# A change to a kernel

A Trainium2 kernel in Tile for eight cores. Each change is traced through the code before it is run; then its result is given, and at the end why.

## The inputs

From the reference program:

~~~python
kernel_name = 'mk_flamingo_gated_d2_seqx_r8_593f73'
~~~

The reference program's inputs, by name, type and shape, before any split over the cores:

~~~text
x: bfloat16 [16, 128, 128]
ctx_1024: bfloat16 [16, 77, 128]
fside_BxS2_0: bfloat16 [16, 77]
g_xattn: bfloat16 [2]
g_ffn: bfloat16 [2]
L0_xattn_W_out: bfloat16 [128, 128]
L0_xattn_b_out: bfloat16 [128]
L0_ffn_expert_sel: bfloat16 [16, 128]
L0_ffn_keys: bfloat16 [16, 128, 32]
L0_ffn_values: bfloat16 [16, 32, 128]
L0_ffn_route_scale: bfloat16 [1]
L1_xattn_Wq: bfloat16 [128, 1024]
L1_xattn_Wk: bfloat16 [128, 1024]
L1_xattn_Wv: bfloat16 [128, 1024]
L1_xattn_Wo: bfloat16 [1024, 128]
L1_ffn_Wg: bfloat16 [8, 128]
L1_ffn_W1: bfloat16 [8, 128, 512]
L1_ffn_b1: bfloat16 [8, 512]
L1_ffn_W2: bfloat16 [8, 512, 128]
L1_ffn_b2: bfloat16 [8, 128]
~~~

## The kernel

This version passes the check below. Lines that stand in the diff are not repeated here, as marked.

~~~python
import numpy as np
import concourse.bass as bass
from concourse import mybir
from concourse.libnrt import (
    PhysicalAddress,
    get_dma_mask_from_physical,
    logical_to_physical_core_id,
)
F16 = mybir.dt.float16
B16 = mybir.dt.bfloat16
F32 = mybir.dt.float32
ACT = mybir.ActivationFunctionType
ALU = mybir.AluOpType
AX = mybir.AxisListType
ENG = mybir.EngineType
NQ = 128
S2 = 77
D = 128
NB = 2
H = 16
HD = 64
E1 = 16
E2 = 8
HID = 512
CAP = 538.0
EPS = 1e-5
SHARD = ("core_a", "core_b", "hbm")
def input_shard_spec():
    return {
        "x": (SHARD, None, None),
        "ctx_1024": (SHARD, None, None),
        "fside_BxS2_0": (SHARD, None),
    }
def kernel(tc, ins, outs):
    nc = tc.nc
    mm = nc.tensor.matmul
    tr = nc.tensor.transpose
    V_ = nc.vector
    A_ = nc.scalar
    P_ = nc.gpsimd
    h16 = lambda a: np.ascontiguousarray(a).astype(np.float16)
    eye = np.eye(128, dtype=np.float32)
    cen = eye - 1.0 / 128
    upper = np.triu(np.ones((128, 128), np.float32), 1)
    ones = np.ones((128, 128), np.float32)
    cst_d = nc.inline_tensor(h16(np.concatenate([eye, cen, ones], axis=1)), name="cst")
    hsel_np = np.zeros((128, H, S2), np.float32)
    for h in range(H):
        hsel_np[h, h, :] = -1.0
    ex_np = np.zeros((128, 4, 128), np.float32)
    for c in range(4):
        for p in range(128):
            ex_np[c * 4 + p // 32, c, p] = 1.0
    cst2_d = nc.inline_tensor(
        h16(np.concatenate([upper, ex_np.reshape(128, -1), hsel_np.reshape(128, -1)], axis=1)), name="cst2"
    )
    low_np = np.zeros((8, 8, 128), np.float32)
    for p in range(8):
        low_np[p, :p, :] = 1.0
    low_d = nc.inline_tensor(h16(low_np), name="lowranks")
    with (
        tc.sbuf_pool(name="w", bufs=1) as W,
        tc.sbuf_pool(name="h", bufs=16) as HP,
        tc.psum_pool(name="ps", bufs=2) as PS,
        tc.manual_schedule(
            engines={ENG.PE, ENG.Activation, ENG.DVE, ENG.Pool, ENG.SP}
        ),
    ):
        def psum(shape, tag, dtype=F32):
            return PS.tile(shape, dtype, name="ps" + tag, tag=tag)
        cnt_ = [0]
        def sb(shape, dtype=F16, name=None):
            cnt_[0] += 1
            return W.tile(shape, dtype, name=name or f"t{cnt_[0]}")
        ctx = sb([S2, NB, D], B16, "ctx")
        x0 = sb([NQ, NB, D], B16, "x0")
        cst = sb([128, 384], F16, "cst")
        wout = sb([D, D], B16, "wout")
        g5 = sb([1, 5], B16, "g5")
        bout = sb([1, D], B16, "bout")
        wq = sb([D, H * HD], B16, "wq")
        wk = sb([D, H * HD], B16, "wk")
        wv = sb([D, H * HD], B16, "wv")
        sel = sb([E1, D], B16, "sel")
        keys = sb([D, E1, 32], B16, "keys")
        vals = sb([128, 4, D], B16, "vals")
        wo = sb([128, 8, D], B16, "wo")
# ... lines 88 to 94 stand in the diff
        w2 = sb([128, E2, 4, D], B16, "w2")
        w1p = sb([D, E2, HID], F16, "w1p")
        nc.sync.dma_start(out=ctx[:], in_=ins["ctx_1024"].rearrange("b k d -> k b d"))
        A_.dma_start(out=cst[:], in_=cst_d[:, :])
        nc.sync.dma_start(out=x0[:], in_=ins["x"].rearrange("b q d -> q b d"))
        A_.dma_start(out=wout[:], in_=ins["L0_xattn_W_out"][:, :])
        A_.preload_act_table_set("natural_log_exp_and_others")
        P_.dma_start(out=g5[:, 0:2], in_=ins["g_xattn"][None, :])
        P_.dma_start(out=bout[:], in_=ins["L0_xattn_b_out"][None, :])
        P_.dma_start(out=g5[:, 2:4], in_=ins["g_ffn"][None, :])
        P_.dma_start(out=g5[:, 4:5], in_=ins["L0_ffn_route_scale"][None, :])
        nc.sync.dma_start(out=wq[:], in_=ins["L1_xattn_Wq"][:, :])
        nc.sync.dma_start(out=wk[:], in_=ins["L1_xattn_Wk"][:, :])
        nc.sync.dma_start(out=sel[:], in_=ins["L0_ffn_expert_sel"][:, :])
        nc.sync.dma_start(out=keys[:], in_=ins["L0_ffn_keys"].rearrange("e d h -> d e h"))
        nc.sync.dma_start(out=cst2[:], in_=cst2_d[:, :])
        nc.sync.dma_start(
            out=vals[:],
            in_=ins["L0_ffn_values"].rearrange("e h d -> (e h) d").rearrange("(c p) d -> p c d", p=128),
        )
        nc.sync.dma_start(out=wv[:], in_=ins["L1_xattn_Wv"][:, :])
        nc.sync.dma_start(out=wo[:], in_=ins["L1_xattn_Wo"].rearrange("(c p) d -> p c d", p=128))
        I, C, ON = (cst[:, i * 128 : (i + 1) * 128] for i in range(3))
        U = cst2[:, 0:128]
        ex = cst2[:, 128:640].rearrange("p (c m) -> p c m", c=4)
        hsel = cst2[:, 640:].rearrange("p (h k) -> p h k", h=H)
        cnts = sb([8, E1], F16, "cnts")
        mycnt = sb([1, E1], F16, "mycnt")
        gath = [sb([NQ, 8, D], B16, f"gath{b}") for b in range(NB)]
        xo = [sb([NQ, D], B16, f"xo{b}") for b in range(NB)]
        cw = sb([S2, NB, D + 1], F16, "cw")
# ... lines 126 to 171 stand in the diff
        def rstd_act(mv, rs):
# ... lines 173 to 253 stand in the diff
        x1 = sb([NQ, NB, D], F32, "x1")
        def x1_out(dst, b):
# ... lines 256 to 302 stand in the diff
        for b in range(NB):
            V_.scalar_tensor_tensor(
                out=wselp[:, b, 0:E1], in0=lg_ps[:, b, 0], scalar=top[:, b, 3:4], in1=pr[:, b], op0=ALU.is_ge, op1=ALU.mult
            )
        wt_ps2 = psum([128, NB, NQ], "T", F16)
        for b in range(NB):
            tr(wt_ps2[:, b], wselp[:, b], I)
        wselT = sb([128, NB, NQ], F16)
# ... lines 311 to 338 stand in the diff
        rs2 = sb([NQ, NB], F32)
        f_ps = [None, None]
        def x2_out(dst, b):
            V_.scalar_tensor_tensor(
                out=dst[:, b], in0=f_ps[b][:], scalar=fsc[:, b : b + 1], in1=x1[:, b], op0=ALU.mult, op1=ALU.add
            )
        def ffn0_values(b):
            f_ps[b] = psum([NQ, D], "T")
            for c in range(4):
                mm(f_ps[b][:], lhsT=hw[b][:, c], rhs=vals[:, c, :], start=(c == 0), stop=(c == 3))
        x2T = [sb([128, 128]) for b in range(NB)]
        x2n = [sb([NQ, D]) for b in range(NB)]
        x2nT = [sb([128, 128]) for b in range(NB)]
        mTp = [sb([128, NQ]) for b in range(NB)]
        mh = [sb([NQ, H], F32) for b in range(NB)]
        PT = [sb([S2, H, NQ]) for b in range(NB)]
        cx = [sb([NQ, H, HD]) for b in range(NB)]
# ... lines 356 to 361 stand in the diff
            copy(eng, dst, ps[:])
        SG = ((0, 6), (6, 6), (12, 4))
        s_t = {}
        def smax_mm(b, i, tag="A"):
            h0, n = SG[i]
            ps = psum([NQ, 6, S2], tag)
            mm(ps[:, 0:n], lhsT=x2T[b][:], rhs=G4[:, h0 : h0 + n, b, :], start=True, stop=True)
            s_t[b, i] = ps
        def smax(b, i):
            h0, n = SG[i]
            V_.tensor_reduce(out=mh[b][:, h0 : h0 + n], in_=s_t[b, i][:, 0:n], axis=AX.X, op=ALU.max)
        def mscale(b):
            V_.tensor_scalar(out=mpad[b][:, 0:H], in0=mh[b][:], scalar1=rs2[:, b : b + 1], scalar2=None, op0=ALU.mult)
        st_t = {}
        def st_g(b, g):
            ps = psum([S2, 4, NQ], "B")
            st_t[b, g] = ps
            for j in range(4):
                h = g * 4 + j
                mm(ps[:, j], lhsT=G4[:, h, b, :], rhs=x2nT[b][:], start=True, stop=False)
                mm(ps[:, j], lhsT=hsel[:, h, :], rhs=mTp[b][:], start=False, stop=True)
        def st_exp(b, g):
            A_.activation(PT[b][:, g * 4 : g * 4 + 4], st_t[b, g][:], ACT.Exp, scale=HD ** -0.5)
        pv_t = {}
        def pv_mm(b, g):
            ps = psum([NQ, 4, HD + 1], "O")
            pv_t[b, g] = ps
            for j in range(4):
                h = g * 4 + j
                mm(ps[:, j], lhsT=PT[b][:, h, :], rhs=V[:, b, h, :], start=True, stop=True)
        def pv_norm(b, g):
            ps = pv_t[b, g]
            hs = slice(g * 4, g * 4 + 4)
            V_.reciprocal(rd[b][:, hs], ps[:, :, HD])
            V_.tensor_tensor(
                out=cx[b][:, hs],
                in0=ps[:, :, 0:HD],
                in1=rd[b][:, hs].unsqueeze(2).to_broadcast([NQ, 4, HD]),
                op=ALU.mult,
            )
        def cx_tr(b, g, eng, tag="A"):
            ps = psum([128, 2, NQ], tag, F16)
            cxf = cx[b][:].rearrange("p h d -> p (h d)")
            for j in range(2):
                c = g * 2 + j
                tr(ps[:, j], cxf[:, c * 128 : (c + 1) * 128], I)
            copy(eng, cxT[b][:, g * 2 : g * 2 + 2], ps[:])
        def attn_out(b):
            ps = psum([NQ, D], "T")
            for c in range(8):
                mm(ps[:], lhsT=cxT[b][:, c, :], rhs=wo[:, c, :], start=(c == 0), stop=(c == 7))
# ... lines 413 to 492 stand in the diff
            es = slice(q * 2, q * 2 + 2)
            nc.sync.dma_start(out=w1[:, es], in_=ins["L1_ffn_W1"][es].rearrange("e d h -> d e h"))
            nc.sync.dma_start(
                out=w1b[:, es], in_=ins["L1_ffn_W1"][es, 0:1, :].rearrange("e o h -> o e h").to_broadcast([D, 2, HID])
            )
        for q in range(2):
            es = slice(q * 4, q * 4 + 4)
# ... lines 500 to 524 stand in the diff
            V_.tensor_scalar(
# ... lines 526 to 613 stand in the diff
            V_.reciprocal(ro[:], om[:])
            ee = sb([NQ, NB, E2], F32)
            es_ = sb([NQ, NB], F32)
            V_.scalar_tensor_tensor(out=ee[:], in0=th[:], scalar=1.0, in1=ro[:], op0=ALU.add, op1=ALU.mult)
            V_.tensor_reduce(out=es_[:], in_=ee[:], axis=AX.X, op=ALU.add)
# ... lines 619 to 628 stand in the diff
                if b == 1:
                    mm(pf, lhsT=ON, rhs=mk[:, 0].rearrange("p k e -> p (k e)"), start=False, stop=False)
                mm(pf, lhsT=lowm[:], rhs=cnts[:], start=False, stop=False)
                mm(pf_ps[:, b, 1], lhsT=ON[0:8, :], rhs=cnts[:, 0:E2], start=False, stop=True)
            wm = sb([NQ, NB, 2, E2], F32)
            V_.scalar_tensor_tensor(
# ... lines 635 to 659 stand in the diff
                    if rank != 0:
                        cc.remote_dma(
                            gath[b][:, rank],
                            xo[b][:],
                            remote_sem=cc.sems[1 + b],
                            pid=PhysicalAddress.from_phys(phys).pnc,
                            routing_id=arm.pa.rid,
                            dma_engine_mask=get_dma_mask_from_physical(arm.pa.phys, phys),
                        )
                    else:
                        total = 0
                        for r in range(1, 8):
                            total += bin(get_dma_mask_from_physical(_phys_of(arm, r), arm.pa.phys)).count("1")
                        cc.wait_inc(cc.sems[1 + b], total, acquire=[gath[b][:]])
# ... lines 674 to 684 stand in the diff
    return logical_to_physical_core_id(base + rank, arm.node_id_4, trn_type="TRN2")
~~~

## The check

Each version is built for the chip and then run in the instruction-level simulator with its race detector on. The run must end, and the outputs must be finite and agree with the reference within bounds. A version can fail by a data race, a semaphore race, a deadlock, NaN or inf, wrong values, a read of memory that it has not written, or a refusal by the build. The simulator fills memory that was never written with NaN and refuses most reads of bytes that still belong to an earlier tile. Tile gives a tile its slot at its first write; tiles of one tag take their slots in the order in which the code first writes them, while other ready work may be reordered; a deadlock over slots is found when the kernel is built.

## Change 1, to the kernel above

~~~diff
--- before.py
+++ after.py
@@ -88,7 +88,7 @@
         cst2 = sb([128, 128 + 512 + H * S2], F16, "cst2")
         fs = sb([S2, NB], B16, "fs")
         wg = sb([E2, D], B16, "wg")
-        b2 = sb([128, D], B16, "b2")
+        b2 = sb([128, E2 * D], B16, "b2")
         lowm = sb([8, 128], F16, "lowm")
         w1 = sb([D, E2, HID], B16, "w1")
         w1b = sb([D, E2, HID], B16, "w1b")
@@ -126,46 +126,22 @@
         V = sb([S2, NB, H, HD + 1], F16, "V")
         wselp = sb([NQ, NB, 128], F16, "wselp")
         mpad = [sb([NQ, 128], F16, f"mpad{b}") for b in range(NB)]
-        cwb = [sb([NQ, 128], F16, f"cwb{b}") for b in range(NB)]
         x3n = [sb([NQ, D], F16, f"x3n{b}") for b in range(NB)]
-        x3f = [sb([NQ, D], F32, f"x3f{b}") for b in range(NB)]
         epsb = sb([128, 1], F32, "epsb")
         half = sb([128, 1], F32, "half")
         V_.memset(epsb[:], EPS)
         V_.memset(half[:], -0.5)
         V_.memset(cw[:, :, D : D + 1], 1.0)
+        neg1 = sb([128, 4], F32, "neg1")
+        V_.memset(neg1[:], -1.0)
         P_.dma_start(out=fs[:], in_=ins["fside_BxS2_0"].rearrange("b k -> k b"), allow_slow_non_contiguous=True)
         P_.dma_start(out=wg[:], in_=ins["L1_ffn_Wg"][:, :])
-        P_.memset(V[:, :, :, HD : HD + 1], 1.0)
-        P_.memset(wselp[:], 0.0)
-        for b in range(NB):
-            P_.memset(mpad[b][:], 0.0)
-            P_.memset(cwb[b][:], 0.0)
-            P_.memset(x3n[b][:, 0:1], 1.0)
-            P_.memset(x3f[b][:, 0:1], 1.0)
-        P_.memset(b2[:], 0.0)
-        P_.dma_start(out=b2[0:E2], in_=ins["L1_ffn_b2"][:, :])
-        for b in range(NB):
-            P_.memset(gath[b][:], 0.0)
-        ctxT = sb([D, NB, S2], F16, "ctxT")
-        ct_ps = psum([D, NB, S2], "A")
-        for b in range(NB):
-            mm(ct_ps[:, b], lhsT=ctx[:, b, :], rhs=I[0:S2, 0:S2], start=True, stop=True)
-        V_.tensor_copy(ctxT[:], ct_ps[:])
-        x0T = sb([128, NB, 128], F16, "x0T")
-        xt_ps = psum([128, NB, 128], "T")
-        for b in range(NB):
-            mm(xt_ps[:, b], lhsT=x0[:, b], rhs=I, start=True, stop=True)
-        ccT = sb([D, NB, S2], F16, "ccT")
-        cc_ps = psum([D, NB, S2], "A")
-        mm(cc_ps[:], lhsT=C, rhs=ctxT[:], start=True, stop=True)
-        A_.copy(ccT[:], cc_ps[:])
-        V_.tensor_copy(x0T[:], xt_ps[:])
-        woutT = sb([D, D], F16, "woutT")
-        wt_ps = psum([D, D], "B")
-        mm(wt_ps[:], lhsT=wout[:], rhs=I, start=True, stop=True)
-        A_.copy(woutT[:], wt_ps[:])
-        def stats(xs, tag, dst, ln_on_act=True):
+        def copy(eng, dst, src):
+            if eng is A_:
+                A_.copy(dst, src)
+            else:
+                V_.tensor_copy(dst, src)
+        def stats(xs, dst):
             st = sb([NQ, 6], F32)
             V_.bn_stats(st[:], xs)
             V_.bn_aggr(dst, st[:])
@@ -173,81 +149,123 @@
             ln = sb(list(rs.shape), F32)
             A_.activation(ln[:], mv, ACT.Ln, bias=epsb[:])
             A_.activation(rs, ln[:], ACT.Exp, scale=-0.5)
-        mv0 = sb([NQ, NB, 2], F32)
-        rs0 = sb([NQ, NB], F32)
-        for b in range(NB):
-            stats(x0[:, b], "0", mv0[:, b])
-        rstd_act(mv0[:, :, 1], rs0[:])
-        rss = sb([NQ, NB], F32)
-        V_.tensor_scalar(out=rss[:], in0=rs0[:], scalar1=D ** -0.5, scalar2=None, op0=ALU.mult)
-        s_ps = psum([NQ, NB, S2], "T")
-        for b in range(NB):
-            mm(s_ps[:, b], lhsT=x0T[:, b], rhs=ccT[:, b], start=True, stop=True)
-        mx = sb([NQ, NB], F32)
-        V_.tensor_reduce(out=mx[:], in_=s_ps[:], axis=AX.X, op=ALU.max)
-        nb = sb([NQ, NB], F32)
-        V_.scalar_tensor_tensor(out=nb[:], in0=mx[:], scalar=-1.0, in1=rss[:], op0=ALU.mult, op1=ALU.mult)
-        g_ps = psum([128, 5], "A")
-        mm(g_ps[:], lhsT=ON[0:1, :], rhs=g5[:], start=True, stop=True)
-        gt = sb([128, 5], F32)
-        ge = sb([128, 4], F32)
-        A_.activation(ge[:], g_ps[:, 0:4], ACT.Exp, scale=2.0)
-        p0 = sb([NQ, NB, S2], F16)
-        for b in range(NB):
-            A_.activation(p0[:, b], s_ps[:, b], ACT.Exp, bias=nb[:, b : b + 1], scale=rss[:, b : b + 1])
-        V_.tensor_scalar(out=ge[:], in0=ge[:], scalar1=1.0, scalar2=None, op0=ALU.add)
-        V_.reciprocal(gt[:, 0:4], ge[:])
-        V_.tensor_scalar(out=gt[:, 0:4], in0=gt[:, 0:4], scalar1=-2.0, scalar2=1.0, op0=ALU.mult, op1=ALU.add)
-        GX0, GX1, GF0, GF1, RG = (gt[:, i : i + 1] for i in range(5))
-        cw_ps = psum([S2, NB, D], "B")
-        for b in range(NB):
-            mm(cw_ps[:, b], lhsT=ctxT[:, b], rhs=woutT[:], start=True, stop=False)
-            mm(cw_ps[:, b], lhsT=ON[0:1, 0:S2], rhs=bout[:], start=False, stop=True)
-        V_.tensor_scalar(out=cw[:, :, 0:D], in0=cw_ps[:], scalar1=GX0[0:S2], scalar2=None, op0=ALU.mult)
-        pt_ps = psum([S2, NB, NQ], "T", F16)
-        for b in range(NB):
-            tr(pt_ps[:, b], p0[:, b], I)
-        pT = sb([S2, NB, NQ], F16)
-        V_.tensor_copy(pT[:], pt_ps[:])
-        V_.tensor_tensor(out=gt[:, 4:5], in0=g_ps[:, 4:5], in1=gt[:, 2:3], op=ALU.mult)
-        o_ps = psum([NQ, NB, D + 1], "T")
-        for b in range(NB):
-            mm(o_ps[:, b], lhsT=pT[:, b], rhs=cw[:, b], start=True, stop=True)
         wqT = sb([128, 8, D], F16, "wqT")
         KT = sb([128, 8, NB * S2], F16, "KT")
         G = sb([D, H, NB * S2], F16, "G")
         G4 = G[:].rearrange("p h (b k) -> p h b k", b=NB)
+        ctxT = sb([D, NB, S2], F16, "ctxT")
         ctxTf = ctxT[:].rearrange("p b k -> p (b k)")
-        def copy(eng, dst, src):
-            if eng is A_:
-                A_.copy(dst, src)
-            else:
-                V_.tensor_copy(dst, src)
-        def pre_wq(g, tag, eng):
-            ps = psum([128, 4, D], tag)
+        fs32 = sb([S2, NB], F32)
+        pre = {}
+        def wq_mm(g, tag):
+            ps = pre["wq", g] = psum([128, 4, D], tag)
             for j in range(4):
                 c = g * 4 + j
                 mm(ps[:, j], lhsT=wq[:, c * 128 : (c + 1) * 128], rhs=C, start=True, stop=True)
-            copy(eng, wqT[:, g * 4 : g * 4 + 4], ps[:])
-        def pre_k(c0, n, tag, eng):
-            ps = psum([128, 3, NB * S2], tag)
+        def wq_cp(g, eng):
+            copy(eng, wqT[:, g * 4 : g * 4 + 4], pre["wq", g][:])
+        CG = ((0, 3), (3, 3), (6, 2))
+        def k_mm(i, tag):
+            c0, n = CG[i]
+            ps = pre["k", i] = psum([128, 3, NB * S2], tag)
             for j in range(n):
                 c = c0 + j
                 mm(ps[:, j], lhsT=wk[:, c * 128 : (c + 1) * 128], rhs=ctxTf, start=True, stop=True)
-            copy(eng, KT[:, c0 : c0 + n], ps[:, 0:n])
-        def pre_g(par, c0, n, tag, eng):
+        def k_cp(i, eng):
+            c0, n = CG[i]
+            copy(eng, KT[:, c0 : c0 + n], pre["k", i][:, 0:n])
+        def g_mm(par, i, tag):
+            c0, n = CG[i]
             r = slice(par * 64, par * 64 + 64)
-            ps = psum([128, 3, NB * S2], tag)
+            ps = pre["g", par, i] = psum([128, 3, NB * S2], tag)
             for j in range(n):
                 c = c0 + j
                 mm(ps[:, j], lhsT=wqT[r, c, :], rhs=KT[r, c, :], start=True, stop=True)
-            copy(eng, G[:].rearrange("p (c t) k -> p t c k", t=2)[:, par, c0 : c0 + n], ps[:, 0:n])
-        def pre_v(b, g, tag):
-            ps = psum([S2, 8, HD], tag)
+        def g_cp(par, i, eng):
+            c0, n = CG[i]
+            copy(eng, G[:].rearrange("p (c t) k -> p t c k", t=2)[:, par, c0 : c0 + n], pre["g", par, i][:, 0:n])
+        def v_mm(b, g, tag):
+            ps = pre["v", b, g] = psum([S2, 8, HD], tag)
             mm(ps[:].rearrange("p h d -> p (h d)"), lhsT=ctxT[:, b], rhs=wv[:, g * 512 : (g + 1) * 512], start=True, stop=True)
-            A_.activation(V[:, b, g * 8 : g * 8 + 8, 0:HD], ps[:], ACT.Copy, scale=fs32[:, b : b + 1])
-        pre_wq(0, "A", A_)
-        pre_wq(1, "B", A_)
+        def v_cp(b, g):
+            A_.activation(V[:, b, g * 8 : g * 8 + 8, 0:HD], pre["v", b, g][:], ACT.Copy, scale=fs32[:, b : b + 1])
+        ct_ps = psum([D, NB, S2], "A")
+        for b in range(NB):
+            mm(ct_ps[:, b], lhsT=ctx[:, b, :], rhs=I[0:S2, 0:S2], start=True, stop=True)
+        V_.tensor_copy(ctxT[:], ct_ps[:])
+        x0T = sb([128, NB, 128], F16, "x0T")
+        xt_ps = psum([128, NB, 128], "T")
+        for b in range(NB):
+            mm(xt_ps[:, b], lhsT=x0[:, b], rhs=I, start=True, stop=True)
+        A_.copy(x0T[:], xt_ps[:])
+        ccT = sb([D, NB, S2], F16, "ccT")
+        cc_ps = psum([D, NB, S2], "A")
+        mm(cc_ps[:], lhsT=C, rhs=ctxT[:], start=True, stop=True)
+        A_.copy(ccT[:], cc_ps[:])
+        woutT = sb([D, D], F16, "woutT")
+        wt_ps = psum([D, D], "B")
+        mm(wt_ps[:], lhsT=wout[:], rhs=I, start=True, stop=True)
+        mv0 = sb([NQ, NB, 2], F32)
+        rs0 = sb([NQ, NB], F32)
+        for b in range(NB):
+            stats(x0[:, b], mv0[:, b])
+        s_ps = psum([NQ, NB, S2], "T")
+        for b in range(NB):
+            mm(s_ps[:, b], lhsT=x0T[:, b], rhs=ccT[:, b], start=True, stop=True)
+        rstd_act(mv0[:, :, 1], rs0[:])
+        g_ps = psum([128, 5], "B")
+        mm(g_ps[:], lhsT=ON[0:1, :], rhs=g5[:], start=True, stop=True)
+        gt = sb([128, 5], F32)
+        ge = sb([128, 4], F32)
+        g4 = sb([128, 1], F32)
+        A_.activation(ge[:], g_ps[:, 0:4], ACT.Exp, scale=2.0)
+        A_.copy(woutT[:], wt_ps[:])
+        A_.copy(g4[:], g_ps[:, 4:5])
+        mx = sb([NQ, NB], F32)
+        V_.tensor_reduce(out=mx[:], in_=s_ps[:], axis=AX.X, op=ALU.max)
+        rss = sb([NQ, NB], F32)
+        V_.tensor_scalar(out=rss[:], in0=rs0[:], scalar1=D ** -0.5, scalar2=None, op0=ALU.mult)
+        nb = sb([NQ, NB], F32)
+        V_.scalar_tensor_tensor(out=nb[:], in0=mx[:], scalar=-1.0, in1=rss[:], op0=ALU.mult, op1=ALU.mult)
+        wq_mm(0, "O")
+        wq_cp(0, V_)
+        cw_ps = psum([S2, NB, D], "A")
+        for b in range(NB):
+            mm(cw_ps[:, b], lhsT=ctxT[:, b], rhs=woutT[:], start=True, stop=False)
+            mm(cw_ps[:, b], lhsT=ON[0:1, 0:S2], rhs=bout[:], start=False, stop=True)
+        wq_mm(1, "O")
+        k_mm(0, "A")
+        k_mm(1, "B")
+        p0 = sb([NQ, NB, S2], F16)
+        for b in range(NB):
+            A_.activation(p0[:, b], s_ps[:, b], ACT.Exp, bias=nb[:, b : b + 1], scale=rss[:, b : b + 1])
+        P_.tensor_scalar(out=ge[:], in0=ge[:], scalar1=1.0, scalar2=None, op0=ALU.add)
+        P_.tensor_tensor(out=ge[:], in0=ge[:], in1=neg1[:], op=ALU.pow)
+        P_.tensor_scalar(out=gt[:, 0:4], in0=ge[:], scalar1=-2.0, scalar2=1.0, op0=ALU.mult, op1=ALU.add)
+        P_.tensor_tensor(out=gt[:, 4:5], in0=g4[:], in1=gt[:, 2:3], op=ALU.mult)
+        GX0, GX1, GF0, GF1, RG = (gt[:, i : i + 1] for i in range(5))
+        P_.memset(wselp[:], 0.0)
+        P_.memset(V[:, :, :, HD : HD + 1], 1.0)
+        for b in range(NB):
+            P_.memset(mpad[b][:], 0.0)
+            P_.memset(x3n[b][:, 0:1], 1.0)
+        P_.tensor_copy(fs32[:], fs[:])
+        P_.memset(b2[:], 0.0)
+        P_.dma_start(out=b2[0:1], in_=ins["L1_ffn_b2"].rearrange("e d -> (e d)")[None, :])
+        for b in range(NB):
+            P_.memset(gath[b][:], 0.0)
+        pt_ps = psum([S2, NB, NQ], "T", F16)
+        for b in range(NB):
+            tr(pt_ps[:, b], p0[:, b], I)
+        pT = sb([S2, NB, NQ], F16)
+        V_.tensor_copy(pT[:], pt_ps[:])
+        A_.activation(cw[:, :, 0:D], cw_ps[:], ACT.Copy, scale=GX0[0:S2])
+        wq_cp(1, A_)
+        k_cp(0, A_)
+        k_cp(1, V_)
+        o_ps = psum([NQ, NB, D + 1], "T")
+        for b in range(NB):
+            mm(o_ps[:, b], lhsT=pT[:, b], rhs=cw[:, b], start=True, stop=True)
         rc = sb([NQ, NB], F32)
         V_.reciprocal(rc[:], o_ps[:, :, D])
         x1b = sb([NQ, NB, D], F16, "x1b")
@@ -256,47 +274,54 @@
             V_.scalar_tensor_tensor(
                 out=dst[:, b], in0=o_ps[:, b, 0:D], scalar=rc[:, b : b + 1], in1=x0[:, b], op0=ALU.mult, op1=ALU.add
             )
-        for b in range(NB):
-            x1_out(x1b, b)
-        x1t_ps = psum([128, NB, 128], "T", F16)
-        for b in range(NB):
-            tr(x1t_ps[:, b], x1b[:, b], I)
-        x1T = sb([128, NB, 128], F16, "x1T")
-        mv1 = sb([NQ, NB, 2], F32)
-        rs1 = sb([NQ, NB], F32)
-        x1_out(x1, 0)
-        A_.copy(x1T[:], x1t_ps[:])
-        stats(x1[:, 0], "1", mv1[:, 0])
-        x1_out(x1, 1)
-        stats(x1[:, 1], "1", mv1[:, 1])
+        k_mm(2, "B")
+        k_cp(2, A_)
         selT = sb([D, 2, E1], F16)
         sl_ps = psum([D, E1], "A")
         mm(sl_ps[:], lhsT=sel[:], rhs=I[0:E1, 0:E1], start=True, stop=True)
         A_.copy(selT[:, 0], sl_ps[:])
         A_.mul(selT[:, 1], sl_ps[:], -1.0)
         keyC = sb([D, 512], F16)
-        kc_ps = psum([D, 512], "B")
+        kc_ps = psum([D, 512], "O")
         mm(kc_ps[:], lhsT=C, rhs=keys[:].rearrange("p e h -> p (e h)"), start=True, stop=True)
+        for b in range(NB):
+            x1_out(x1b, b)
+        x1t_ps = psum([128, NB, 128], "T", F16)
+        for b in range(NB):
+            tr(x1t_ps[:, b], x1b[:, b], I)
+        x1T = sb([128, NB, 128], F16, "x1T")
+        A_.copy(x1T[:], x1t_ps[:])
+        mv1 = sb([NQ, NB, 2], F32)
+        rs1 = sb([NQ, NB], F32)
+        for b in range(NB):
+            stats(x1b[:, b], mv1[:, b])
         selC = sb([D, 2, E1], F16)
         sc_ps = psum([D, 2, E1], "A")
         mm(sc_ps[:], lhsT=C, rhs=selT[:], start=True, stop=True)
         A_.copy(selC[:], sc_ps[:])
-        A_.copy(keyC[:], kc_ps[:])
-        lg_ps = psum([NQ, NB, 2, E1], "T")
+        lg_ps = psum([NQ, NB, 2, E1], "B")
         for b in range(NB):
             mm(lg_ps[:, b], lhsT=x1T[:, b], rhs=selC[:], start=True, stop=True)
         rstd_act(mv1[:, :, 1], rs1[:])
         pe = sb([NQ, NB, E1], F32)
         top = sb([NQ, NB, 8], F32)
         for b in range(NB):
+            V_.max(top[:, b], lg_ps[:, b, 0])
+        for b in range(NB):
             A_.activation(pe[:, b], lg_ps[:, b, 1], ACT.Exp, scale=rs1[:, b : b + 1])
-            V_.max(top[:, b], lg_ps[:, b, 0])
+        for b in range(NB):
+            x1_out(x1, b)
+        A_.copy(keyC[:], kc_ps[:])
         hr = [sb([128, 4, NQ], F16) for b in range(NB)]
+        h_ps = []
         for b in range(NB):
             ps = psum([128, 4, NQ], "O")
+            h_ps.append(ps)
             for c in range(4):
                 mm(ps[:, c], lhsT=keyC[:, c * 128 : (c + 1) * 128], rhs=x1T[:, b], start=True, stop=True)
             A_.activation(hr[b][:], ps[:], ACT.Relu)
+        g_mm(0, 0, "A")
+        g_mm(1, 0, "A")
         V_.tensor_scalar(out=pe[:], in0=pe[:], scalar1=1.0, scalar2=None, op0=ALU.add)
         pr = sb([NQ, NB, E1], F32)
         V_.reciprocal(pr[:], pe[:])
@@ -311,28 +336,22 @@
         sm = sb([NQ, NB], F32)
         V_.tensor_reduce(out=sm[:], in_=wselp[:, :, 0:E1], axis=AX.X, op=ALU.add)
         V_.tensor_copy(wselT[:], wt_ps2[:])
-        pre_k(0, 3, "A", A_)
-        pre_k(3, 3, "B", A_)
-        pre_k(6, 2, "A", A_)
         V_.tensor_scalar(out=sm[:], in0=sm[:], scalar1=1e-9, scalar2=None, op0=ALU.max)
         rsm = sb([NQ, NB], F32)
         V_.reciprocal(rsm[:], sm[:])
         fsc = sb([NQ, NB], F32)
         V_.scalar_tensor_tensor(out=fsc[:], in0=rsm[:], scalar=RG, in1=rs1[:], op0=ALU.mult, op1=ALU.mult)
-        fs32 = sb([S2, NB], F32)
-        V_.tensor_copy(fs32[:], fs[:])
+        g_cp(0, 0, A_)
+        g_cp(1, 0, A_)
         hw = [sb([128, 4, NQ], F16) for b in range(NB)]
         for b in range(NB):
             ps = psum([128, 4, NQ], "O")
             for c in range(4):
                 mm(ps[:, c], lhsT=ex[:, c, :], rhs=wselT[:, b], start=True, stop=True)
             V_.tensor_tensor(out=hw[b][:], in0=ps[:], in1=hr[b][:], op=ALU.mult)
-        pre_g(0, 0, 3, "B", A_)
-        pre_g(0, 3, 3, "A", A_)
-        pre_g(0, 6, 2, "B", A_)
-        pre_g(1, 0, 3, "A", A_)
-        pre_g(1, 3, 3, "B", A_)
-        pre_g(1, 6, 2, "A", A_)
+        g_mm(0, 1, "B")
+        g_cp(0, 1, A_)
+        g_mm(1, 1, "A")
         x2b = sb([NQ, NB, D], F16, "x2b")
         x2 = sb([NQ, NB, D], F32, "x2")
         mv2 = sb([NQ, NB, 2], F32)
@@ -356,6 +375,8 @@
         rd = [sb([NQ, H], F32) for b in range(NB)]
         cxT = [sb([128, 8, NQ]) for b in range(NB)]
         x3 = [sb([NQ, D], F32) for b in range(NB)]
+        x3h = [sb([NQ, D]) for b in range(NB)]
+        x3l = [sb([NQ, D]) for b in range(NB)]
         def transp(dst, src, eng, tag="T"):
             ps = psum([128, NQ], tag, F16)
             tr(ps[:], src, I)
@@ -413,80 +434,83 @@
             V_.scalar_tensor_tensor(out=x3[b][:], in0=ps[:], scalar=GX1, in1=x2[:, b], op0=ALU.mult, op1=ALU.add)
         def x2_norm(b):
             V_.tensor_scalar(
-                out=x2n[b][:], in0=x2[:, b], scalar1=mv2[:, b, 0:1], scalar2=rs2[:, b : b + 1], op0=ALU.subtract, op1=ALU.mult
+                out=x2n[b][:], in0=x2b[:, b], scalar1=mv2[:, b, 0:1], scalar2=rs2[:, b : b + 1], op0=ALU.subtract, op1=ALU.mult
             )
         ffn0_values(0)
         x2_out(x2b, 0)
-        x2_out(x2, 0)
-        transp(x2T[0][:], x2b[:, 0], A_)
+        transp(x2T[0][:], x2b[:, 0], A_, "B")
+        g_cp(1, 1, A_)
+        g_mm(0, 2, "O")
+        g_mm(1, 2, "O")
+        stats(x2b[:, 0], mv2[:, 0])
         ffn0_values(1)
-        stats(x2[:, 0], "2", mv2[:, 0])
-        rstd_act(mv2[:, 0, 1:2], rs2[:, 0:1])
-        for i in range(2):
-            smax_mm(0, i)
         x2_out(x2b, 1)
+        smax_mm(0, 0)
+        stats(x2b[:, 1], mv2[:, 1])
+        rstd_act(mv2[:, :, 1], rs2[:])
+        transp(x2T[1][:], x2b[:, 1], A_, "B")
+        g_cp(0, 2, A_)
+        g_cp(1, 2, A_)
+        smax_mm(0, 1)
+        smax(0, 0)
         x2_norm(0)
-        transp(x2nT[0][:], x2n[0][:], A_)
-        smax(0, 0)
+        x2_norm(1)
+        smax(0, 1)
         smax_mm(0, 2)
-        x2_out(x2, 1)
-        transp(x2T[1][:], x2b[:, 1], A_)
-        smax(0, 1)
-        pre_v(0, 0, "O")
-        pre_v(0, 1, "O")
+        transp(x2nT[0][:], x2n[0][:], A_, "B")
+        transp(x2nT[1][:], x2n[1][:], A_, "B")
         smax(0, 2)
         mscale(0)
-        transp(mTp[0][:], mpad[0][:], V_)
-        stats(x2[:, 1], "2", mv2[:, 1])
-        rstd_act(mv2[:, 1, 1:2], rs2[:, 1:2])
+        v_mm(0, 0, "O")
+        v_cp(0, 0)
+        v_mm(0, 1, "O")
+        v_cp(0, 1)
+        smax_mm(1, 0)
+        smax(1, 0)
+        transp(mTp[0][:], mpad[0][:], V_, "B")
         st_g(0, 0)
         st_exp(0, 0)
-        smax_mm(1, 0)
         smax_mm(1, 1)
-        x2_norm(1)
-        smax(1, 0)
+        smax(1, 1)
         st_g(0, 1)
         st_exp(0, 1)
-        transp(x2nT[1][:], x2n[1][:], A_)
+        smax_mm(1, 2)
+        smax(1, 2)
+        mscale(1)
+        v_mm(1, 0, "O")
+        v_cp(1, 0)
+        v_mm(1, 1, "O")
+        v_cp(1, 1)
         pv_mm(0, 0)
-        smax_mm(1, 2)
         st_g(0, 2)
         st_exp(0, 2)
+        transp(mTp[1][:], mpad[1][:], V_, "A")
         pv_norm(0, 0)
-        smax(1, 1)
+        st_g(0, 3)
         pv_mm(0, 1)
-        cx_tr(0, 0, A_, "T")
-        st_g(0, 3)
         st_exp(0, 3)
-        smax(1, 2)
-        mscale(1)
-        transp(mTp[1][:], mpad[1][:], V_)
+        cx_tr(0, 0, V_)
         pv_norm(0, 1)
         st_g(1, 0)
+        pv_mm(0, 2)
         st_exp(1, 0)
-        pv_mm(0, 2)
-        cx_tr(0, 1, A_)
+        cx_tr(0, 1, V_)
         pv_norm(0, 2)
         st_g(1, 1)
+        pv_mm(0, 3)
         st_exp(1, 1)
-        pv_mm(0, 3)
         cx_tr(0, 2, V_)
         pv_norm(0, 3)
         st_g(1, 2)
-        pre_v(1, 0, "O")
+        pv_mm(1, 0)
         st_exp(1, 2)
         cx_tr(0, 3, V_)
-        pre_v(1, 1, "O")
+        x2_out(x2, 0)
+        pv_norm(1, 0)
+        st_g(1, 3)
         attn_out(0)
-        pv_mm(1, 0)
-        st_g(1, 3)
         st_exp(1, 3)
         A_.preload_act_table_set("gelu_and_others")
-        lw = [sb([D, E2], F16) for i in range(2)]
-        wgc = sb([E2, D], F16)
-        wg0 = sb([E2, 1], F32)
-        wgl = sb([E2, D], F16)
-        wgf = sb([E2, D], F32)
         pid = nc.sync.partition_id()
         nc.sync.dma_start(out=lowm[:], in_=low_d[bass.ds(pid, 1), :, :].rearrange("a r q -> (a r) q"))
         for q in range(4):
@@ -500,25 +524,35 @@
             nc.sync.dma_start(out=w2[:, es], in_=ins["L1_ffn_W2"][es].rearrange("e (p c) d -> p e c d", c=4))
         for e in range(E2):
             P_.tensor_tensor(out=w1p[:, e], in0=w1[:, e], in1=w1b[:, e], op=ALU.subtract)
-        P_.dma_start(out=w1p[0:1], in_=ins["L1_ffn_b1"][None, :, :])
-        P_.tensor_copy(wg0[:], wg[:, 0:1])
-        P_.tensor_scalar(out=wgf[:], in0=wg[:], scalar1=wg0[:], scalar2=None, op0=ALU.subtract)
-        P_.tensor_copy(wgc[:], wgf[:])
-        P_.tensor_tensor(out=wgl[:], in0=wgf[:], in1=wgc[:], op=ALU.subtract)
+            if e % 4 == 3:
+                P_.dma_start(out=w1p[0:1, e - 3 : e + 1], in_=ins["L1_ffn_b1"][None, e - 3 : e + 1, :])
         w1v = w1p[:].rearrange("p e (m c) -> p e c m", c=4)
         mv3 = sb([NQ, NB, 2], F32)
         ve3 = sb([NQ, NB], F32)
         rs3 = sb([NQ, NB], F32)
         x3nT = [sb([128, 128]) for b in range(NB)]
-        x3l = [sb([NQ, D]) for b in range(NB)]
-        x3lT = [sb([128, 128]) for b in range(NB)]
-        lg = sb([NQ, NB, E2], F32)
+        x3T = [sb([128, 2, 128]) for b in range(NB)]
         vt = sb([NQ, NB, 8], F32)
         mk = sb([NQ, NB, 2, E2], F16)
-        for b in range(NB):
-            P_.memset(x3l[b][:, 0:1], 0.0)
+        th = sb([NQ, NB, E2], F32)
+        hrs = sb([NQ, NB], F32)
+        hm = sb([NQ, NB], F32)
+        def gate_weights():
+            wgT = sb([D, E2], F16)
+            ps = psum([D, E2], "T")
+            mm(ps[:], lhsT=wg[:], rhs=I[0:E2, 0:E2], start=True, stop=True)
+            V_.tensor_copy(wgT[:], ps[:])
+            ps = psum([D, E2], "T")
+            mm(ps[:], lhsT=C, rhs=wgT[:], start=True, stop=True)
+            V_.tensor_copy(wgh[:], ps[:])
+            V_.tensor_tensor(out=wgl[:], in0=ps[:], in1=wgh[:], op=ALU.subtract)
+        wgh = sb([D, E2], F16)
+        wgl = sb([D, E2], F16)
+        def split3(b):
+            V_.tensor_copy(x3h[b][:], x3[b][:])
+            V_.tensor_tensor(out=x3l[b][:], in0=x3[b][:], in1=x3h[b][:], op=ALU.subtract)
         def ln3_stats(b):
-            stats(x3[b][:], "3", mv3[:, b])
+            stats(x3[b][:], mv3[:, b])
             V_.tensor_scalar(out=ve3[:, b : b + 1], in0=mv3[:, b, 1:2], scalar1=EPS, scalar2=None, op0=ALU.add)
             P_.tensor_tensor(out=rs3[:, b : b + 1], in0=ve3[:, b : b + 1], in1=half[:], op=ALU.pow)
         def ln3_norm(b):
@@ -526,88 +560,102 @@
                 out=x3n[b][:, 1:D], in0=x3[b][:, 1:D], scalar1=mv3[:, b, 0:1], scalar2=rs3[:, b : b + 1],
                 op0=ALU.subtract, op1=ALU.mult,
             )
-        def ln3_low(b):
-            V_.tensor_scalar(
-                out=x3f[b][:, 1:D], in0=x3[b][:, 1:D], scalar1=mv3[:, b, 0:1], scalar2=rs3[:, b : b + 1],
-                op0=ALU.subtract, op1=ALU.mult,
-            )
-            V_.tensor_tensor(out=x3l[b][:, 1:D], in0=x3f[b][:, 1:D], in1=x3n[b][:, 1:D], op=ALU.subtract)
-        def gate_weights():
-            for i, src in enumerate((wgc, wgl)):
-                ps = psum([D, E2], "T", F16)
-                tr(ps[:], src[:], I[0:E2, 0:E2])
-                V_.tensor_copy(lw[i][:], ps[:])
-        def gate_mm(b):
-            ps = psum([NQ, E2], "T")
-            mm(ps[:], lhsT=x3nT[b][:], rhs=lw[0][:], start=True, stop=False)
-            mm(ps[:], lhsT=x3nT[b][:], rhs=lw[1][:], start=False, stop=False)
-            mm(ps[:], lhsT=x3lT[b][:], rhs=lw[0][:], start=False, stop=True)
-            V_.tensor_copy(lg[:, b], ps[:])
-            V_.max(vt[:, b], lg[:, b])
-            for k in range(2):
-                V_.tensor_scalar(out=mk[:, b, k], in0=lg[:, b], scalar1=vt[:, b, k : k + 1], scalar2=None, op0=ALU.is_equal)
+        def tr3(b):
+            ps = psum([128, 2, 128], "T", F16)
+            tr(ps[:, 0], x3h[b][:], I)
+            tr(ps[:, 1], x3l[b][:], I)
+            V_.tensor_copy(x3T[b][:], ps[:])
+        l_ps = [None, None]
+        def gate(b):
+            ps = l_ps[b] = psum([NQ, E2], "O")
+            mm(ps[:], lhsT=x3T[b][:, 0], rhs=wgh[:], start=True, stop=False)
+            mm(ps[:], lhsT=x3T[b][:, 0], rhs=wgl[:], start=False, stop=False)
+            mm(ps[:], lhsT=x3T[b][:, 1], rhs=wgh[:], start=False, stop=True)
+            V_.max(vt[:, b], ps[:])
+            V_.tensor_tensor(
+                out=mk[:, b],
+                in0=ps[:].unsqueeze(1).to_broadcast([NQ, 2, E2]),
+                in1=vt[:, b, 0:2].unsqueeze(2).to_broadcast([NQ, 2, E2]),
+                op=ALU.is_equal,
+            )
+        def gate_tanh(b):
+            V_.tensor_scalar(out=hrs[:, b : b + 1], in0=rs3[:, b : b + 1], scalar1=0.5, scalar2=None, op0=ALU.mult)
+            V_.scalar_tensor_tensor(
+                out=hm[:, b : b + 1], in0=vt[:, b, 0:1], scalar=-1.0, in1=hrs[:, b : b + 1], op0=ALU.mult, op1=ALU.mult
+            )
+            A_.activation(th[:, b], l_ps[b][:], ACT.Tanh, scale=hrs[:, b : b + 1], bias=hm[:, b : b + 1])
         hT = {}
-        def w1_unit(b, e, tag):
-            ps = psum([128, 4, NQ], tag)
+        units = [(b, e) for b in range(NB) for e in range(E2)]
+        def w1_unit(i):
+            b, e = units[i]
+            ps = psum([128, 4, NQ], "AB"[i % 2])
             for c in range(4):
                 mm(ps[:, c], lhsT=w1v[:, e, c], rhs=x3nT[b][:], start=True, stop=True)
-            hT[b, e] = HP.tile([128, 4, NQ], F16, name="hT", tag="hT")
-            A_.activation(hT[b, e][:], ps[:], ACT.Gelu)
-        acc = [sb([NQ, D], F32) for b in range(NB)]
-        cwt = sb([NQ, NB, E2], F32)
-        def w2_unit(b, e, tag):
-            ps = psum([NQ, D], tag)
+            hT[i] = HP.tile([128, 4, NQ], F16, name="hT", tag="hT")
+            A_.activation(hT[i][:], ps[:], ACT.Gelu)
+        y16 = [sb([NQ, E2, D]) for b in range(NB)]
+        y_ps = {}
+        def w2_unit(i):
+            b, e = units[i]
+            q = i // 4
+            if i % 4 == 0:
+                y_ps[q] = psum([NQ, 4, D], "O")
+                mm(
+                    y_ps[q][:].rearrange("p e d -> p (e d)"), lhsT=ON, rhs=b2[:, (e // 4) * 512 : (e // 4) * 512 + 512],
+                    start=True, stop=False,
+                )
             for c in range(4):
-                mm(ps[:], lhsT=hT[b, e][:, c], rhs=w2[:, e, c, :], start=(c == 0), stop=(c == 3))
-            dst = acc[b][:] if e < E2 - 1 else xo[b][:]
-            V_.scalar_tensor_tensor(
-                out=dst, in0=ps[:], scalar=cwt[:, b, e : e + 1], in1=acc[b][:], op0=ALU.mult, op1=ALU.add
-            )
-        ln3_stats(0)
-        pv_norm(1, 0)
-        cx_tr(1, 0, A_)
-        pv_mm(1, 1)
-        pv_mm(1, 2)
-        pv_norm(1, 1)
-        cx_tr(1, 1, V_)
-        ln3_norm(0)
-        transp(x3nT[0][:], x3n[0][:], V_)
-        w1_unit(0, 0, "B")
-        pv_mm(1, 3)
-        pv_norm(1, 2)
-        cx_tr(1, 2, V_)
-        w1_unit(0, 1, "B")
-        pv_norm(1, 3)
-        cx_tr(1, 3, V_)
-        gate_weights()
-        attn_out(1)
-        ln3_stats(1)
-        w1_unit(0, 2, "B")
-        ln3_low(0)
-        transp(x3lT[0][:], x3l[0][:], V_)
-        ln3_norm(1)
-        transp(x3nT[1][:], x3n[1][:], V_)
-        w1_unit(0, 3, "B")
-        ln3_low(1)
-        transp(x3lT[1][:], x3l[1][:], V_)
-        gate_mm(0)
-        gate_mm(1)
-        tot_ps = psum([1, E1], "O")
-        for b in range(NB):
-            mm(tot_ps[:], lhsT=ON[:, 0:1], rhs=mk[:, b].rearrange("p k e -> p (k e)"), start=(b == 0), stop=(b == 1))
-        V_.tensor_copy(mycnt[:], tot_ps[:])
-        hm = sb([NQ, NB], F32)
-        V_.tensor_scalar(out=hm[:], in0=vt[:, :, 0], scalar1=-0.5, scalar2=None, op0=ALU.mult)
-        th = sb([NQ, NB, E2], F32)
-        for b in range(NB):
-            A_.activation(th[:, b], lg[:, b], ACT.Tanh, scale=0.5, bias=hm[:, b : b + 1])
-        for e in range(4, 8):
-            w1_unit(0, e, "AB"[e % 2])
+                mm(y_ps[q][:, e % 4], lhsT=hT[i][:, c], rhs=w2[:, e, c, :], start=False, stop=(c == 3 and e % 4 == 3))
+        def y_cp(q, eng):
+            b, half_ = divmod(q, 2)
+            copy(eng, y16[b][:, half_ * 4 : half_ * 4 + 4], y_ps[q][:])
         with tc.collective(
             replica_groups=[list(range(8))], shared_outs=[cnts[:], gath[0][:], gath[1][:]], sems=3
         ) as cc:
+            gate_weights()
+            split3(0)
+            ln3_stats(0)
+            cx_tr(1, 0, V_)
+            pv_mm(1, 1)
+            pv_mm(1, 2)
+            pv_norm(1, 1)
+            x2_out(x2, 1)
+            cx_tr(1, 1, V_)
+            ln3_norm(0)
+            transp(x3nT[0][:], x3n[0][:], V_)
+            pv_mm(1, 3)
+            w1_unit(0)
+            pv_norm(1, 2)
+            cx_tr(1, 2, V_)
+            w1_unit(1)
+            pv_norm(1, 3)
+            cx_tr(1, 3, V_)
+            attn_out(1)
+            split3(1)
+            w1_unit(2)
+            ln3_stats(1)
+            tr3(1)
+            tr3(0)
+            gate(1)
+            gate(0)
+            tot_ps = psum([1, E1], "T")
+            for b in range(NB):
+                mm(tot_ps[:], lhsT=ON[:, 0:1], rhs=mk[:, b].rearrange("p k e -> p (k e)"), start=(b == 0), stop=(b == 1))
+            V_.tensor_copy(mycnt[:], tot_ps[:])
             inc = cc.remote_dma_broadcast_einops(cnts[:], mycnt[:], remote_sem=cc.sems[0], repeat="R p f -> S (R p) f")
             cc.wait_inc(cc.sems[0], inc, acquire=[cnts[:]])
+            ln3_norm(1)
+            transp(x3nT[1][:], x3n[1][:], V_)
+            w1_unit(3)
+            gate_tanh(0)
+            gate_tanh(1)
+            w2_unit(0)
+            w1_unit(4)
+            w2_unit(1)
+            w1_unit(5)
+            w2_unit(2)
+            w1_unit(6)
+            w2_unit(3)
             om = sb([NQ, NB, E2], F32)
             V_.tensor_scalar(out=om[:], in0=th[:], scalar1=-1.0, scalar2=1.0, op0=ALU.mult, op1=ALU.add)
             ro = sb([NQ, NB, E2], F32)
@@ -619,10 +667,15 @@
             re = sb([NQ, NB], F32)
             V_.reciprocal(re[:], es_[:])
             V_.tensor_scalar(out=re[:], in0=re[:], scalar1=GF1, scalar2=None, op0=ALU.mult)
-            eg = sb([NQ, NB, E2], F32)
+            eg = sb([NQ, NB, 2, E2], F32)
             for b in range(NB):
-                V_.tensor_scalar(out=eg[:, b], in0=ee[:, b], scalar1=re[:, b : b + 1], scalar2=None, op0=ALU.mult)
-            pf_ps = psum([NQ, NB, 2, E2], "O")
+                for k in range(2):
+                    V_.scalar_tensor_tensor(
+                        out=eg[:, b, k], in0=ee[:, b], scalar=re[:, b : b + 1], in1=mk[:, b, k], op0=ALU.mult, op1=ALU.mult
+                    )
+            y_cp(0, V_)
+            w1_unit(7)
+            pf_ps = psum([NQ, NB, 2, E2], "T")
             for b in range(NB):
                 pf = pf_ps[:, b].rearrange("p k e -> p (k e)")
                 mm(pf, lhsT=U, rhs=mk[:, b].rearrange("p k e -> p (k e)"), start=True, stop=False)
@@ -635,25 +688,28 @@
                 out=wm[:].rearrange("p b k e -> p (b k e)"),
                 in0=pf_ps[:].rearrange("p b k e -> p (b k e)"),
                 scalar=CAP,
-                in1=mk[:].rearrange("p b k e -> p (b k e)"),
+                in1=eg[:].rearrange("p b k e -> p (b k e)"),
                 op0=ALU.is_lt,
                 op1=ALU.mult,
             )
-            ws = sb([NQ, NB, E2], F32)
-            V_.tensor_tensor(out=ws[:], in0=wm[:, :, 0], in1=wm[:, :, 1], op=ALU.add)
-            V_.tensor_tensor(out=cwt[:], in0=ws[:], in1=eg[:], op=ALU.mult)
-            cwT = [sb([128, NQ]) for b in range(NB)]
-            for b in range(NB):
-                V_.tensor_copy(cwb[b][:, 0:E2], cwt[:, b])
-                transp(cwT[b][:], cwb[b][:], V_)
-                ps = psum([NQ, D], "T")
-                mm(ps[:], lhsT=cwT[b][:], rhs=b2[:], start=True, stop=True)
-                V_.tensor_tensor(out=acc[b][:], in0=ps[:], in1=x3[b][:], op=ALU.add)
-            for e in range(E2):
-                w2_unit(0, e, "OT"[e % 2])
-                w1_unit(1, e, "AB"[e % 2])
+            cwt = sb([NQ, NB, E2], F32)
+            V_.tensor_tensor(out=cwt[:], in0=wm[:, :, 0], in1=wm[:, :, 1], op=ALU.add)
+            dg = [sb([NQ, E2, NQ]) for b in range(NB)]
+            def diag(b, e, eng):
+                if eng is A_:
+                    A_.activation(dg[b][:, e], I, ACT.Copy, scale=cwt[:, b, e : e + 1])
+                else:
+                    V_.tensor_scalar(out=dg[b][:, e], in0=I, scalar1=cwt[:, b, e : e + 1], scalar2=None, op0=ALU.mult)
+            acc = [None, None]
+            def combine(b, e0, e1):
+                if e0 == 0:
+                    acc[b] = psum([NQ, D], "T")
+                for e in range(e0, e1):
+                    mm(acc[b][:], lhsT=dg[b][:, e], rhs=y16[b][:, e], start=(e == 0), stop=(e == E2 - 1))
+            def finish(b):
+                V_.tensor_tensor(out=xo[b][:], in0=acc[b][:], in1=x3[b][:], op=ALU.add)
             def send(b):
-                nc.sync.dma_start(out=out_b(0, b), in_=xo[b][:])
+                nc.sync.dma_start(out=outs[0][b], in_=xo[b][:])
                 for arm in tc.SwitchCoreId([ENG.Pool], n=512):
                     rank = arm.logical % 8
                     phys = _phys_of(arm, 0)
@@ -674,11 +730,38 @@
                 nc.sync.dma_start(
                     out=outs[0].rearrange("(r b) q d -> q b r d", b=NB)[:, b, 1:8], in_=gath[b][:, 1:8]
                 )
-            def out_b(r, b):
-                return outs[0][r * NB + b]
+            for e in range(E2):
+                diag(0, e, V_)
+            w2_unit(4)
+            w1_unit(8)
+            w2_unit(5)
+            w1_unit(9)
+            combine(0, 0, 4)
+            w2_unit(6)
+            w1_unit(10)
+            w2_unit(7)
+            y_cp(1, V_)
+            w1_unit(11)
+            w2_unit(8)
+            combine(0, 4, 8)
+            finish(0)
             send(0)
             for e in range(E2):
-                w2_unit(1, e, "OT"[e % 2])
+                diag(1, e, V_)
+            w1_unit(12)
+            w2_unit(9)
+            w1_unit(13)
+            w2_unit(10)
+            w1_unit(14)
+            w2_unit(11)
+            y_cp(2, V_)
+            w1_unit(15)
+            combine(1, 0, 4)
+            for i in range(12, 16):
+                w2_unit(i)
+            y_cp(3, V_)
+            combine(1, 4, 8)
+            finish(1)
             send(1)
 def _phys_of(arm, rank):
     base = arm.logical % 128 - arm.logical % 8
~~~

### Trace

1. Hunks in order.
 - `b2` becomes [128, 1024] B16.
 - `cwb`, `x3f` and the early memsets go; `neg1` is added; `copy` and `stats(xs, dst)` are redefined.
 - The prologue is split into matmul and copy halves (`wq_mm`/`wq_cp`, `k_*`, `g_*`, `v_*`). The gate tanh moves to `P_`; `fs32` is filled by `P_`.
 - Statistics now read `x1b`/`x2b`. `lg_ps` goes to tag B and `kc_ps` to O.
 - `x2_out(x2, b)` moves late and transposes use tags A/B.
 - `w1p` row 0 is loaded in two DMAs.
 - The router uses `x3h`/`x3l`, `x3T`, `wgh`/`wgl`; `l_ps` sits on O.
 - `w2_unit` accumulates four experts in one bank `y_ps[q]`; `y16`, `dg` and `combine` replace the running `acc`.
 - The collective context opens earlier.

2. Prologue slots: two per tag. A: `ct_ps`, `cc_ps`, `cw_ps`, k0, `sl_ps`, `sc_ps`, g(0,0), g(1,0), g(1,1). Does any wait for a later read? `cw_ps` needs `ct_ps` copied: `V_.tensor_copy(ctxT...)` stands above it. k0 needs `cc_ps` copied, also above. `sl_ps` follows `A_.activation(cw[:, :, 0:D], ...)`; g(1,1) follows `g_cp(0, 0, A_)`. B: `wt_ps`, `g_ps`, k1, k2, `lg_ps`, g(0,1); k1 needs `A_.copy(woutT...)`, printed before. O: wq0, wq1, `kc_ps`, h0, h1, hw0, hw1; h1 needs `A_.copy(keyC...)`, printed before the h loop. Each recycled slot has its last reader earlier in the code.

3. Tag T early: `xt_ps`, `s_ps`, `pt_ps`, `o_ps`, `x1t_ps`, `wt_ps2`. `o_ps` stays until `x1_out(x1, b)`, which precedes `tr(wt_ps2...)`. Closed.

4. Suspicion: does moving `x2_out(x2, 1)` starve T? `f_ps[0]` and `f_ps[1]` take both slots. No T tile appears until `attn_out(0)`, because transposes name "B" or "A" and `cx_tr` defaults to A. `x2_out(x2, 0)` precedes `attn_out(0)`, freeing one slot. Then `gate_weights()` asks for two T tiles while `f_ps[1]` is still live, its last reader being `x2_out(x2, 1)` several lines on. The `attn_out(0)` tile is released by its write of `x3[0]`; the first gate tile takes that freed slot and is released by `V_.tensor_copy(wgT...)`; the second takes the same slot. Slots come from whatever is free, so `f_ps[1]` may keep the other. Only a strict rotation would block here, and slots are handed out from a free pool. `x2_out(x2, 1)` comes before `transp(x3nT[0]...)` and before `attn_out(1)`, which reads `x2[:, 1]`.

5. Late O: pv(1,0) is normalised before the collective block; pv(1,1) and pv(1,2) fill both slots, pv(1,3) follows `pv_norm(1, 1)`. `gate(1)` and `gate(0)` come after `pv_norm(1, 3)`. Their tiles live until `gate_tanh`, both printed before `w2_unit(0)` writes `y_ps[0]`. `y_ps[1]` starts at i=4; `y_ps[2]` at i=8 after `y_cp(0)`; `y_ps[3]` at i=12 after `y_cp(1)`. `hT` has 16 tiles and 16 slots.

6. New Pool operands. `ge`, `g4`, `neg1`, `gt` are all SBUF; PSUM is read by `A_.activation(ge...)` and `A_.copy(g4...)`. ge = e^(2x), +1, ^-1, then 1 − 2/(…): tanh. `gt[:, 4:5]` reads `gt[:, 2:3]`, written the line before. The Trainium skill's GPSIMD page warns that consecutive Pool instructions do not order different cores; here each partition stays on its own core, and the tiles are tracked.

7. First writers. `wselp`, `mpad`, the ones column of `V` and `x3n[:, 0:1]` are still memset ahead of their readers. `fs32` is written by `P_.tensor_copy` before `v_cp`. `x1` is written by `x1_out(x1, b)` before `x2_out(x2b, 0)`. G groups: `smax_mm(0, 0)` reads heads 0 to 5, c 0 to 2, filled by `g_cp(0,0)` and `g_cp(1,0)`; heads 6 to 11 need group 1, printed before; heads 12 to 15 need group 2, copied before `smax_mm(0, 2)`. `wgh` and `wgl` are bound before `gate_weights()` is called.

8. Bias accumulation. `y_ps[q]` starts with ones times `b2[:, 512 slice]`: row 0 holds the flattened biases, the other rows zero, so every token gets b2[e]. N = 512 fp32 is exactly one bank. Do the four slices add? The Trainium skill's PSUM page says a matmul without the first flag adds where the bit is set; the opening matmul set all 512 columns. No second start touches that bank. For i=3, e=3, slice 3 receives the stop; reads come after in `y_cp(0)`.

9. Router arithmetic. `C` entries 1 − 1/128 and 1/128 are exact in F16. Logits are x3·(C wg) in two-part precision, missing only low × low. Top-2 ignores the positive `rs3`, which is legitimate for ordering. `V_.max` sees 8 values; `is_equal` compares the same fp32 PSUM values with maxima drawn from them, one PSUM input. `th` = tanh(rs/2·(l − max)), bias `hm` = −max·rs/2. Then (1+th)/(1−th) is as before.

10. Weights. `eg[:, b, k]` carries the mask; `wm` = (pf < 538)·eg; `cwt` sums over k. This equals the old (ws·eg). `dg` = diag(cwt) in F16, so `dg.T @ y16` scales rows; errors near 5e-4 precede a B16 output. `finish` adds `x3`. Order: `y_cp(0)` before `combine(0, 0, 4)`, `y_cp(1)` before `combine(0, 4, 8)`, `y_cp(2)` and `y_cp(3)` before theirs. w1 units 0 to 15 each precede their w2 unit; units 8 to 15 need `x3nT[1]`, transposed before `w1_unit(3)`.

11. Late A/B/T: w1 units alternate A and B, each drained by its Gelu; `tr3`, `tot_ps`, `pf_ps`, `acc` on T each have their reader before the next need. `acc[0]` is open across `combine(0,0,4)` and `combine(0,4,8)` in a bank of its own.

12. Collective: `gath` memsets remain ahead of the context; `cnts` has no local write. Broadcast follows `mycnt`; `wait_inc(cc.sems[0], inc, acquire=[cnts[:]])` precedes the matmuls that read `cnts`. No Pool work the broadcast needs is printed after the wait, since `ln3_stats(1)` precedes it. `send` keeps its semaphores and totals.

13. Space grows by roughly 8 KiB (`y16` 4, `dg` 4, `b2` 1.75, less the removed tiles), against a listed sum near half the limit. `w1p[0:1, e - 3 : e + 1]` is written after the four subtractions it overlays, for e=3 and e=7.

14. Forecast: nothing traced fails. The riskiest access is `gate_weights()` on tag T with `f_ps[1]` live; it closes on the free slot left by `attn_out(0)`, whose reader is `V_.scalar_tensor_tensor(out=x3[b][:], ...)`. A pass is expected, with the residual doubt on that slot choice.

Verdict before the run: it passes the check (chance of passing: 77 in 100).

### Result

The version passed the check.

## Why change 1 passed

A near version deadlocked:

~~~text
concourse.bass_interp.DeadlockException: Deadlock detected!
Tile psT_800 (needed by I-801, InstMatmult from kernel.py::382) is waiting for a slot of tag 'T' of pool 'ps' (bufs=2); all of that tag's slots are held by psT_781, psT_787.
If the tiles on a line above must be live at the same time, raise bufs= for their tag or give some of them another tag.
Core 0, ins I-802, InstTensorCopy from kernel.py::143 deadlocked waiting for instruction I-801, InstMatmult from kernel.py::382 to complete in instruction I-802
Core 0, ins I-804, InstMatmult from kernel.py::593 deadlocked waiting for instruction I-801, InstMatmult from kernel.py::382 to start in instruction I-804
[cut]
~~~

From that version to this one:

~~~diff
--- before.py
+++ after.py
@@ -568,5 +568,5 @@
         l_ps = [None, None]
         def gate(b):
-            ps = l_ps[b] = psum([NQ, E2], "T")
+            ps = l_ps[b] = psum([NQ, E2], "O")
             mm(ps[:], lhsT=x3T[b][:, 0], rhs=wgh[:], start=True, stop=False)
             mm(ps[:], lhsT=x3T[b][:, 0], rhs=wgl[:], start=False, stop=False)
@@ -606,5 +606,5 @@
                 )
             for c in range(4):
-                mm(y_ps[q][:, e % 4], lhsT=hT[i][:, c], rhs=w2[:, e, c, :], start=False, stop=(c == 3))
+                mm(y_ps[q][:, e % 4], lhsT=hT[i][:, c], rhs=w2[:, e, c, :], start=False, stop=(c == 3 and e % 4 == 3))
         def y_cp(q, eng):
             b, half_ = divmod(q, 2)
@@ -639,5 +639,5 @@
             gate(1)
             gate(0)
-            tot_ps = psum([1, E1], "O")
+            tot_ps = psum([1, E1], "T")
             for b in range(NB):
                 mm(tot_ps[:], lhsT=ON[:, 0:1], rhs=mk[:, b].rearrange("p k e -> p (k e)"), start=(b == 0), stop=(b == 1))
~~~

The tightest place is the router's logit tile. `l_ps[b]` must stay live from `gate(b)` to the Tanh in `gate_tanh(b)`, and between them stands `transp(x3nT[1][:], x3n[1][:], V_)`, which takes tag T by default. `ps = l_ps[b] = psum([NQ, E2], "O")` keeps the two logit tiles off T. The next O tile is `y_ps[0]` in `w2_unit(0)`, after both `gate_tanh` calls.

The near version had `"T"` there. The diff takes only `l_ps` off tag T, and the count of ids agrees: psT_781 and psT_787 are `l_ps[1]` and `l_ps[0]`, six ids apart: tile, three `mm`, `V_.max`, `V_.tensor_tensor`. psT_800 is then the transpose into `x3nT[1]`. Its copy I-802 blocks the Vector queue. `hrs` and `hm` come behind that copy, so the Tanh that would free a slot never runs. I-804, a `w1_unit` matmul, waits behind I-801.

`tot_ps` moved to T for the mirror reason: on O it would need a third slot before `gate_tanh` (not run). The changed `stop` has no part in this message. The deciding rule, that a tag has `bufs=2` slots and each is held until its tile's last reader, comes from the message and the code.

On a chip. No chip run of this version is shown, and a pass in the simulator leaves that open.

The trace in hindsight. The forecast was right. Step 5 decided it: "Their tiles live until `gate_tanh`, both printed before `w2_unit(0)`" closes the O side.

Step 14 names "`gate_weights()` on tag T" as the riskiest access. What it says of the slots there holds, but the near version shows the place to watch: the pair `l_ps` against the T transpose into `x3nT[1]`. Step 11 omits that transpose from its T list, and step 1's "transposes use tags A/B" is false for the two into `x3nT`, which keep the default T. Step 9's "1/128" is −1/128, still exact in F16. Step 13's "roughly 8 KiB" recounts to about 6.7 KiB: some 11.4 KiB added, 4.7 removed.

Step 4 reads slots as a free pool, and the pass settles its doubt. Step 13's "near half the limit" is low: the kernel and the diff together print every tile, and after the change they sum to some 129 KiB a partition, about six tenths of the 208 KiB that the Trainium skill's SBUF page gives as usable.

To carry over. When a change keeps a PSUM tile live across later code, list every tile of its tag, default tags included, first written before its last reader, and count those live at the same time against `bufs`. Check too whether that reader's inputs queue behind the tile that would wait.
